# Decoder layer with differential self-attention, cross-attention and a feed-forward block

A Trainium2 kernel in raw Bass, and a series of changes to it. Each change is traced through the code, then its result is given.

The kernel takes 16 batches through one decoder layer. Every engine walks the same list `ORDER`, and the shift of a step (1, 0 or -1) decides whether an iteration runs it for the next, the present or the previous batch. Operands are split into a high and a low part, and `product` sums three matmuls per block into PSUM. `ps_b` has two slots, assigned by `batch_order` in `SLOT_B`, while `ps_f` is one bank that several products use in turn. Order between engines comes mainly from semaphores wrapped in `Signal`, whose `at(batch, key)` turns a step into a count, and from each engine's own program order.

## The inputs

The reference program's inputs, by name, type and shape:

~~~text
x: float32 [16, 256, 512]
ctx_2048: float32 [16, 256, 512]
L0_attn_Wq: float32 [512, 512]
L0_attn_Wk: float32 [512, 512]
L0_attn_Wv: float32 [512, 512]
L0_attn_Wo: float32 [512, 512]
L0_attn_lambda_q1: float32 [16]
L0_attn_lambda_k1: float32 [16]
L0_attn_lambda_q2: float32 [16]
L0_attn_lambda_k2: float32 [16]
L0_attn_subln_weight: float32 [32]
L0_xattn_Wq: float32 [256, 256]
L0_xattn_bq: float32 [256]
L0_xattn_Wk: float32 [256, 256]
L0_xattn_bk: float32 [256]
L0_xattn_Wv: float32 [256, 256]
L0_xattn_bv: float32 [256]
L0_xattn_Wo: float32 [256, 256]
L0_xattn_bo: float32 [256]
L0_ffn_W_up: float32 [2048, 512]
L0_ffn_W_gate: float32 [2048, 512]
L0_ffn_W_down: float32 [512, 2048]
~~~

## The kernel

This version passes the check below. Parts that the changes do not touch are left out, as marked.

~~~python
from contextlib import ExitStack
import concourse.bass as bass
from concourse import mybir
f32, f16, f8 = mybir.dt.float32, mybir.dt.float16, mybir.dt.float8e4
ALU, ACT, AX = mybir.AluOpType, mybir.ActivationFunctionType, mybir.AxisListType
P = 128
NB, T, D = 16, 256, 512
TB, KB = T // P, D // P
HEADS = 16
HD = D // HEADS // 2
NM = 2 * HEADS
CH = T
HC = CH // HEADS
E = 2048
EB = E // P
EPS = 1e-5
Q_EPS = 1e-8
LAMBDA_INIT = 0.8 - 0.6 * 2.718281828459045 ** (-0.3 * 12)
SCALE = HD ** -0.5
W_UP = 256.0
P_SHIFT = 32.0
ROWS_A = 96
ROWS_B = 98
GROUPS = 8
GCOLS = 1024
CHUNK = 1024
A_ITEMS = {1: NM // GROUPS, 2: HEADS * KB // GROUPS}
CHUNKS = {1: NM // 2, 2: HEADS * 2}
PER_GROUP = {s: CHUNKS[s] // GROUPS for s in (1, 2)}
LOOK = {1: 2, 2: 2}
NG = 4
N32, NPH = 4, 4
AV_LAG = 3
D_PARTS = 4
def product_of(s):
    return {"QK": ("QKP", *s[1:], 1), "VV": ("VVP", *s[1:], 1), "OP2": ("OP2P", 0, 1),
            "UG": ("UGP", *s[1:], 1)}.get(s[0], (s[0] + "P", *s[1:]))
def batch_order():
    o, slot_b, state = [], {}, {"last": 1, "held": None}
    def put(shift, *steps):
        for s in steps:
            if s[0] == "S" or s[0] in B_PRODUCTS and s[2:] != (1,):
                slot = 1 - (state["last"] if state["held"] is None else state["held"])
                slot_b[s[:2] if s[0] in TWO_PARTS else s] = state["last"] = slot
                if s[0] in TWO_PARTS:
                    state["held"] = slot
            if s[0] in ("UG", "LN2"):
                state["held"] = None
            o.append((shift, s))
    def up_gate(e):
        put(-1, ("UG", e), *([("UL", e - 1)] if e >= 1 else []))
    def up_gate_product(e):
        put(-1, ("UGP", e, 0), ("UGP", e, 1))
    def attention(st, extra):
        n, per = CHUNKS[st], PER_GROUP[st]
        share = A_ITEMS[st] // per
        late = {}
        lag = AV_LAG + 2
        for c in range(n + lag):
            last = c - n
            if st == 2 and last >= 0:
                break
            g = c // per + LOOK[st]
            if c < n:
                put(0, ("S", st, c))
            if st == 1 and c == 0:
                put(-1, ("CAST", 2, CHUNKS[2] - 1), ("SUB", 2, CHUNKS[2] - 1))
            put(0, *late.pop(c, []))
            if c < n and g < GROUPS:
                at = g * A_ITEMS[st] + (c % per) * share
                put(0, *[("A", st, at + i) for i in range(share)])
                if c % per == per - 1:
                    put(0, ("TM", st, g))
                    late.setdefault(c + 1, []).append(("T", st, g))
            if 1 <= c <= n:
                put(0, ("CAST", st, c - 1), ("SUB", st, c - 1))
            if st == 1 and c < AV_LAG:
                put(-1, ("AV", 2, CHUNKS[2] - AV_LAG + c))
                if c == AV_LAG - 1:
                    put(-1, ("AVE", 2, CHUNKS[2] // 4 - 1))
            for shift, step in extra.get(c, []):
                put(shift, step)
            done = c - AV_LAG
            if 0 <= done < n:
                put(0, ("AV", st, done))
                if st == 1:
                    put(0, ("AVE", 1, done))
                    if done % 4 == 3:
                        late.setdefault(c + 1, []).append(("R1", done // 4))
                        late.setdefault(c + 2, []).append(("R1N", done // 4))
                elif done % 4 == 3:
                    put(0, ("AVE", 2, done // 4))
                    if done % 16 == 15:
                        late.setdefault(c + 1, []).append(("R2", done // 16))
    first, second = {}, {}
    def at(table, c, shift, *steps):
        table.setdefault(c, []).extend((shift, s) for s in steps)
    at(first, 0, 0, ("QKD", 1))
    at(first, 3, -1, ("R2", 1))
    at(first, 3, 0, ("V2P", 0))
    at(first, 4, -1, ("OTP",), ("OT",))
    at(first, 4, 0, ("V2", 0), ("V2P", 1))
    at(first, 5, -1, ("OP2P", 0, 0))
    at(first, 6, -1, ("OP2P", 0, 1), ("LN2",))
    at(first, 6, 0, ("V2", 1))
    at(first, 7, 0, ("K2P", 0))
    at(first, 7, -1, ("LN2N",))
    at(first, 8, 0, ("LOADX",), ("K2", 0))
    at(first, 8, -1, ("FTP",))
    at(first, 9, 0, ("K2P", 1))
    at(first, 9, -1, ("FT",))
    at(first, 10, 0, ("K2", 1))
    at(first, 10, -1, ("UGP", 0, 0))
    at(first, 11, -1, ("UGP", 0, 1))
    at(first, 12, -1, ("UG", 0))
    at(first, 13, -1, ("UGP", 1, 0))
    at(first, 14, -1, ("UGP", 1, 1))
    at(first, 15, -1, ("UG", 1), ("UL", 0))
    at(first, 17, -1, ("UGP", 2, 0), ("UGP", 2, 1))
    at(first, 19, -1, ("UG", 2), ("UL", 1))
    at(second, 0, 1, ("XT",))
    for p in range(D_PARTS):
        at(second, p, -1, ("DN", 0, p))
        at(second, 17 + p, -1, ("DN", 1, p))
    at(second, 4, -1, ("FV", 0))
    at(second, 19, -1, ("FN", 0))
    at(second, 21, -1, ("FV", 1), ("FN", 1))
    at(second, 3, 1, ("XS",), ("XC",))
    at(second, 6, 1, ("CS",))
    for j in range(KB):
        at(second, 5 + 3 * j, 1, ("QKP", j, 0))
        at(second, 6 + 3 * j, 1, ("QKP", j, 1))
        at(second, 7 + 3 * j, 1, ("QK", j))
    for tb in range(TB):
        at(second, 22 + 3 * tb, 1, ("VVP", tb, 0))
        at(second, 23 + 3 * tb, 1, ("VVP", tb, 1))
        at(second, 24 + 3 * tb, 1, ("VV", tb))
    at(second, 17, 1, ("QKD", 0))
    for g in range(LOOK[1]):
        for k in range(2):
            at(second, 24 + 2 * g + k, 1, *[("A", 1, g * A_ITEMS[1] + 2 * k + i) for i in range(2)])
        at(second, 25 + 2 * g, 1, ("TM", 1, g))
        at(second, 26 + 2 * g, 1, ("T", 1, g))
    attention(1, first)
    put(0, ("ATP",), ("AT",))
    up_gate_product(3)
    put(0, ("OPP",))
    up_gate(3)
    put(0, ("LN1",))
    up_gate_product(4)
    put(0, ("LN1N",))
    up_gate(4)
    up_gate_product(5)
    put(0, ("X1",), ("Q2P",))
    up_gate(5)
    put(0, ("Q2",))
    up_gate_product(6)
    up_gate(6)
    for g in range(LOOK[2]):
        put(0, *[("A", 2, g * A_ITEMS[2] + i) for i in range(A_ITEMS[2])])
        put(0, ("TM", 2, g))
        if g == 0:
            up_gate_product(7)
            up_gate(7)
            put(-1, ("UL", EB // 2 - 1))
        put(0, ("T", 2, g))
    attention(2, second)
    return o, slot_b
B_PRODUCTS = ("ATP", "OPP", "Q2P", "OTP", "OP2P", "FTP", "UGP")
TWO_PARTS = ("OP2P", "UGP")
ORDER, SLOT_B = batch_order()
SHIFT = {s: shift for shift, s in ORDER}
assert len(SHIFT) == len(ORDER)
OWN = [s for shift in (1, 0, -1) for sh, s in ORDER if sh == shift]
RING_B = list(SLOT_B)
RING_F = [s for _, s in ORDER if s[0] in ("QKP", "VVP", "DN") and s[2] == 0 or s[0] in ("V2P", "K2P")]
RING_A = [s for s in OWN if s[0] in ("A", "T")]
AV_RING = [s for s in OWN if s[0] == "AVE"]
SUMS = [("R1", q) for q in range(4)] + [("R2", h) for h in range(2)]
assert len(RING_A) % 2 == 0 and len(SUMS) % 2 == 0
LINKS = {"TM": 1, "R1": 6, "R2": 1, "LN1": 2, "LN2": 2, "UG": 1, "FV": 2}
def item_of(s):
    return s[:2] if s[0] in TWO_PARTS else s
def item_before(ring, slots, it, s):
    n, looped = ring.index(s), not isinstance(it, int)
    def shift_of(t):
        return SHIFT[t] if t in SHIFT else SHIFT[(*t, 0)]
# ... lines 188 to 197 left out
def cast_on_act(st, c):
    return c < 10 if st == 1 else c % 4 != 1
def sub_on_pool(st, c):
    return c % 4 != 3 if c < (10 if st == 1 else 24) else c % 2 == 0
def sums_item(ave):
    _, st, i = ave
    return ("R1", i // 4) if st == 1 else ("R2", i // 4)
class Signal:
    def __init__(self, sem, keys, step=1, base=0):
        self.sem, self.step, self.keys, self.base = sem, step, list(keys), base
        self.place = {k: n + 1 for n, k in enumerate(self.keys)}
        assert len(self.place) == len(self.keys)
    def at(self, batch, key):
        return batch * (len(self.keys) * self.step) + (self.place[key] * self.step + self.base)
def decoder_kernel(nc, xT, x, ctx_in, wa, wx, w_ffn, sub_w, lam_in, b_qk, b_v, b_o, out):
    ctx = ExitStack()
    with ctx:
        def sb(name, shape, dt):
            return ctx.enter_context(nc.sbuf_tensor(name, shape, dt))
        def sem(name):
            return ctx.enter_context(nc.semaphore(name))
# ... lines 219 to 283 left out
        ps_a = ctx.enter_context(nc.psum_tensor("ps_a", [P, 2, 512], f32))
        ps_b = ctx.enter_context(nc.psum_tensor("ps_b", [P, 2, 1024], f32))
        ps_v = ctx.enter_context(nc.psum_tensor("ps_v", [P, 512], f32))
        ps_f = ctx.enter_context(nc.psum_tensor("ps_f", [P, 512], f32))
        slot_a = {s: n % 2 for n, s in enumerate(RING_A)}
        def bank_a(s):
            return ps_a[:, slot_a[s], :]
        def bank_b(s):
            return ps_b[:, SLOT_B[item_of(s)], :]
        def keys(*kinds):
            return [s for s in OWN if s[0] in kinds]
# ... lines 295 to 312 left out
        a_free = Signal(sem("a_free"), RING_A)
        scores_full = Signal(sem("scores_full"), chunks)
        b_full = Signal(sem("b_full"), [("ATP",), ("OPP",), ("Q2P",), ("OTP",), ("OP2P", 0, 1)])
        proj_full = Signal(sem("proj_full"), [s for s in keys("QKP", "VVP") if s[2] == 1])
        ctx_full = Signal(sem("ctx_full"), keys("V2P", "K2P"))
        exp_done = Signal(sem("exp_done"), chunks)
        av_full = Signal(sem("av_full"), keys("AV"))
        av_free = Signal(sem("av_free"), AV_RING)
        sums_read = Signal(sem("sums_read"), SUMS)
        hi_done = Signal(sem("hi_done"), keys("AT", "X1", "Q2", "OT"))
        lo_done = Signal(sem("lo_done"), keys("AT", "X1", "Q2", "OT"))
        x_hi = Signal(sem("x_hi"), keys("XS", "CS", "QK", "VV"))
        x_lo = Signal(sem("x_lo"), keys("XS", "CS"))
        vv_lo = Signal(sem("vv_lo"), keys("VV"))
        qk_lo = Signal(sem("qk_lo"), keys("QK"))
        ctx_hi = Signal(sem("ctx_hi"), keys("V2", "K2"))
        ctx_lo = Signal(sem("ctx_lo"), keys("V2", "K2"))
        ctx_value = Signal(sem("ctx_value"), keys("V2", "K2"))
        full_done = Signal(sem("full_done"), keys("Q2"))
        y_done = Signal(sem("y_done"), [("LN1",), ("LN2",)])
        cast_act = Signal(sem("cast_act"), [s for s in keys("CAST") if cast_on_act(*s[1:])])
        cast_dve = Signal(sem("cast_dve"), [s for s in keys("CAST") if not cast_on_act(*s[1:])])
        sub_pool = Signal(sem("sub_pool"), [s for s in keys("SUB") if sub_on_pool(*s[1:])])
        sub_dve = Signal(sem("sub_dve"), [s for s in keys("SUB") if not sub_on_pool(*s[1:])])
        max_split = Signal(sem("max_split"), keys("TM"))
        ms_done = Signal(sem("ms_done"), keys("R1"))
        rms_done = Signal(sem("rms_done"), keys("R1"))
# ... lines 340 to 358 left out
        flink = Signal(sem("flink"), [(s, k) for s in keys("UG", "FV") for k in range(LINKS[s[0]])])
        def cast_of(st, c):
            return (cast_act if cast_on_act(st, c) else cast_dve), ("CAST", st, c)
        def sub_of(st, c):
            return (sub_pool if sub_on_pool(st, c) else sub_dve), ("SUB", st, c)
        def b_release(item):
            taken = (item[0][:-1], *item[1:])
            return {"S": (exp_done, item), "OPP": (y_done, ("LN1",)), "OP2P": (y_done, ("LN2",)),
                    "Q2P": (full_done, taken), "FTP": (fx_lo, taken), "UGP": (hid_done, item[1:2] and item[1])}\
                .get(item[0], (lo_done, taken))
        def f_release(item):
            taken = (item[0][:-1], item[1])
            return {"DN": (fy_done, item[1]), "V2P": (ctx_value, taken), "K2P": (ctx_value, taken), "QKP": (qk_lo, taken)}\
                .get(item[0], (vv_lo, taken))
        def wait_last(eng, signal, batch, key):
            if not isinstance(batch, int) or batch > 0:
                eng.wait_ge(signal.sem, signal.at(batch - 1, key))
        def chunk_index(st, c):
            return c if st == 1 else CHUNKS[1] + c
        def chunk_before(st, c, n):
            i = chunk_index(st, c) - n
            if i < 0:
                i += len(chunks)
                return (chunks[i][1], chunks[i][2]), False
            return (chunks[i][1], chunks[i][2]), True
        def up_of(s):
            return bank_b(product_of(s)).rearrange("p (j w t) -> p j w t", j=2, w=2)[:, :, 0, :]
        def gate_of(s):
            return bank_b(product_of(s)).rearrange("p (j w t) -> p j w t", j=2, w=2)[:, :, 1, :]
        block = ctx.enter_context(nc.Block())
        def run(eng, step):
            def iteration(it):
                for shift, s in ORDER:
                    if not isinstance(it, int) or 0 <= it + shift < NB:
                        step(it + shift, s)
            iteration(-1)
            iteration(0)
            with eng.Fori(1, NB - 1) as it:
                iteration(it)
            iteration(NB - 1)
            iteration(NB)
        @block.sync
        def _(sp):
# ... lines 402 to 414 left out
            def step(b, s):
                if s[0] == "XT":
                    if not isinstance(b, int) or b >= 2:
                        sp.wait_ge(hid_lo.sem, hid_lo.at(b - 2, EB // 2 - 1))
                    else:
                        wait_last(sp, x_lo, b, ("CS",))
                    sp.dma_start(stage.rearrange("p (k t) -> p k t", k=KB), xT[b, :, :, :]).then_inc(xt_in.sem, 16)
                elif s[0] == "XC":
                    sp.wait_ge(x_lo.sem, x_lo.at(b, ("XS",)))
                    sp.dma_start(stage.rearrange("p (k t) -> p k t", k=TB),
                                 ctx_in[b, :, :].rearrange("(k p) t -> p k t", p=P)).then_inc(ctx_loaded.sem, 16)
                elif s[0] == "LOADX":
                    wait_last(sp, norm_done, b, ("LN2",))
                    sp.dma_start(xr, x[b, :, :].rearrange("(k p) t -> p k t", p=P)).then_inc(x_in.sem, 16)
                elif s[0] == "QKD":
                    i = s[1]
                    if not isinstance(b, int) or b > 0:
                        wait_last(sp, scores_full, b, ("S", 2, (i + 1) * CHUNKS[2] // 2 - 1))
                    elif i == 0:
                        sp.wait_ge(s_set_pool, 7)
                    sp.wait_ge(qk_lo.sem, qk_lo.at(b, ("QK", 2 * i + 1)))
                    for which, op in ((0, q_op), (1, k_op)):
                        for r, half in enumerate((qk_h, qk_l, qk_h, qk_l) if which == 0 else (qk_h, qk_l, qk_l, qk_h)):
                            src = half[:, i * 1024:(i + 1) * 1024].rearrange("p (c w t) -> p c w t", c=2, w=2)
                            sp.dma_start(op[16 * r:16 * r + 16, i * 4096:(i + 1) * 4096], src[:, :, which, :])\
                                .then_inc(ops1_in[i].sem, 16)
                elif s[0] == "Q2":
                    sp.wait_ge(hi_done.sem, hi_done.at(b, s))
                    sp.wait_ge(lo_done.sem, lo_done.at(b, s))
                    for r, half in enumerate((qk_h, qk_l, qk_h, qk_l)):
                        sp.dma_start(q_op[16 * r:16 * r + 16, :], half[:, 0:1024].rearrange("p (c t) -> p c t", c=2))\
                            .then_inc(ops2_in.sem, 16)
                elif s[0] == "AT":
                    sp.wait_ge(scores_full.sem, scores_full.at(b, ("S", 1, CHUNKS[1] - 1)))
                    sp.wait_ge(ctx_lo.sem, ctx_lo.at(b, ("K2", 1)))
                    for r, half in enumerate((qk_h, qk_l, qk_l, qk_h)):
                        sp.dma_start(k_op[16 * r:16 * r + 16, :], half[:, 1024:2048].rearrange("p (c t) -> p c t", c=2))\
                            .then_inc(ops2_in.sem, 16)
                elif s[0] == "T":
                    st, g = s[1], s[2]
                    sp.wait_ge(a_free.sem, a_free.at(b, s))
                    sp.dma_start(q_op[96:98, g * GCOLS:(g + 1) * GCOLS], mrow[:, g % NG, :])\
# ... lines 457 to 464 left out
        def _(pe):
# ... lines 466 to 470 left out
            def product(dst, lhs, rhs, blocks, n):
                for k in blocks:
                    (lh, ll), (rh, rl) = lhs(k), rhs(k)
                    for j, (a, c) in enumerate(((lh, rh), (lh, rl), (ll, rh))):
                        last = pe.matmul(dst, a, c, start=k == 0 and j == 0, stop=k == n - 1 and j == 2)
                return last
            def b_slot(b, s):
                before = item_before(RING_B, SLOT_B, b - SHIFT[s], item_of(s))
                if before:
                    signal, key = b_release(before[0])
                    pe.wait_ge(signal.sem, signal.at(before[1], key))
            def f_slot(b, s):
                before = item_before(RING_F, None, b - SHIFT[s], s)
                if before:
                    signal, key = f_release(before[0])
                    pe.wait_ge(signal.sem, signal.at(before[1], key))
            def a_slot(b, s):
                n = RING_A.index(s)
                if n >= 2:
                    pe.wait_ge(a_free.sem, a_free.at(b, RING_A[n - 2]))
                else:
                    wait_last(pe, a_free, b, RING_A[n - 2])
            def take_wait(dst):
                pe.matmul(dst, ident16[:, :], ident16[:, 0:1], start=True, stop=True)
            def step(b, s):
# ... lines 496 to 500 left out
                if kind == "QKP":
                    j, w = s[1], s[2]
                    if w == 0:
                        f_slot(b, s)
                        if j == 0:
                            pe.wait_ge(x_lo.sem, x_lo.at(b, ("XS",)))
                    last = product(ps_f[:, w * T:(w + 1) * T],
                                   lambda k: (wa_h[:, w, k, j * P:(j + 1) * P], wa_l[:, w, k, j * P:(j + 1) * P]),
# ... lines 509 to 520 left out
                elif kind == "V2P":
                    f_slot(b, s)
                    if s[1] == 0:
                        pe.wait_ge(x_lo.sem, x_lo.at(b, ("CS",)))
                    for i in range(2):
                        tb = 2 * s[1] + i
# ... lines 527 to 537 left out
                elif kind in ("Q2P", "OP2P"):
                    w, src = (0, ("X1",)) if kind == "Q2P" else (3, ("OT",))
                    if kind == "Q2P" or s[2] == 0:
                        pe.wait_ge(lo_done.sem, lo_done.at(b, src))
                        pe.wait_ge(hi_done.sem, hi_done.at(b, src))
                    for ob in range(TB) if kind == "Q2P" else (s[2],):
                        last = product(dst[:, ob * 512:(ob + 1) * 512],
# ... lines 545 to 566 left out
                elif kind == "T":
                    st, g = s[1], s[2]
                    a_slot(b, s)
                    pe.wait_ge(max_split.sem, max_split.at(b, ("TM", st, g)))
                    pe.transpose(bank_a(s).bitcast(f16)[0:16, 0:P], mhl[:, g % NG, :], ident16[:, :])\
                        .then_inc(a_full.sem, 1)
# ... lines 573 to 588 left out
                                             q_op[0:ROWS_B, h * D:(h + 1) * D], start=True, stop=True)
                    last.then_inc(scores_full.sem, 1)
                elif kind == "AV":
                    st, c = s[1], s[2]
                    first = st == 1 or c % 4 == 0
                    if first:
                        n = AV_RING.index(("AVE", st, c if st == 1 else c // 4))
                        if n >= 1:
                            pe.wait_ge(av_free.sem, av_free.at(b, AV_RING[n - 1]))
                        else:
                            wait_last(pe, av_free, b, AV_RING[-1])
                    if c == 0:
                        signal, key = (vv_lo, ("VV", TB - 1)) if st == 1 else (ctx_lo, ("V2", 1))
                        pe.wait_ge(signal.sem, signal.at(b, key))
                    signal, key = cast_of(st, c)
                    pe.wait_ge(signal.sem, signal.at(b, key))
                    signal, key = sub_of(st, c)
                    pe.wait_ge(signal.sem, signal.at(b, key))
                    buf = chunk_index(st, c) % NPH
                    start = first
                    for j in range(2):
                        for tb in range(TB if st == 1 else KB):
                            for kb in range(TB if st == 1 else 1):
                                for part in (prob_hi, prob_lo):
                                    if st == 1:
# ... lines 614 to 629 left out
                elif kind == "OPP":
                    pe.wait_ge(lo_done.sem, lo_done.at(b, ("AT",)))
                    pe.wait_ge(hi_done.sem, hi_done.at(b, ("AT",)))
                    for tb in range(TB):
                        last = product(dst[:, tb * 512:(tb + 1) * 512],
# ... lines 635 to 644 left out
                elif kind == "FTP":
                    pe.wait_ge(norm_done.sem, norm_done.at(b, ("LN2",)))
                    for k in range(KB):
                        for tb in range(TB):
# ... lines 649 to 668 left out
                elif kind == "DN":
                    tb, p = s[1], s[2]
                    n = EB // D_PARTS
                    if p == 0:
                        f_slot(b, s)
                        if tb == 0:
                            pe.wait_ge(hid_hi.sem, hid_hi.at(b, EB // 2 - 1))
                            pe.wait_ge(hid_lo.sem, hid_lo.at(b, EB // 2 - 1))
                        take_wait(ps_f[:, 0:1])
                    for e in range(p * n, (p + 1) * n):
# ... lines 679 to 686 left out
        def _(act):
# ... lines 688 to 699 left out
            def cast_chunk(eng, b, st, c):
                eng.wait_ge(exp_done.sem, exp_done.at(b, ("S", st, c)))
                before, same = chunk_before(st, c, NPH)
                if same:
                    eng.wait_ge(av_full.sem, av_full.at(b, ("AV", *before)))
                else:
                    wait_last(eng, av_full, b, ("AV", *before))
                i = chunk_index(st, c)
                return eng.activation(prob_hi[i % NPH], prob32[i % N32], ACT.Copy)
            def step(b, s):
                kind = s[0]
                if kind in ("XS", "CS"):
                    signal, dst = (xt_in, fx_h) if kind == "XS" else (ctx_loaded, ctx_h)
                    act.wait_ge(signal.sem, signal.at(b, "x"))
                    act.activation(dst[:, :], stage, ACT.Copy).then_inc(x_hi.sem, 1)
                elif kind == "QK":
# ... lines 716 to 724 left out
                elif kind in ("V2", "K2"):
                    j = s[1]
                    act.wait_ge(ctx_value.sem, ctx_value.at(b, s))
                    if s == ("K2", 0):
                        act.wait_ge(ops1_in[1].sem, ops1_in[1].at(b, "x"))
# ... lines 730 to 735 left out
                elif kind == "Q2":
                    act.wait_ge(full_done.sem, full_done.at(b, s))
                    act.activation(qk_h[:, 0:1024], work, ACT.Copy).then_inc(hi_done.sem, 1)
                elif kind in ("AT", "OT"):
                    act.wait_ge(b_full.sem, b_full.at(b, product_of(s)))
                    act.activation(act_h[:, :], bank_b(product_of(s)), ACT.Copy).then_inc(hi_done.sem, 1)
                elif kind == "X1":
                    act.wait_ge(norm_done.sem, norm_done.at(b, ("LN1",)))
# ... lines 744 to 786 left out
        def _(pool):
# ... lines 788 to 802 left out
            pool.memset(k_op[96:98, :], -1.0).then_inc(s_set_pool, 1)
            def step(b, s):
                if s[0] == "SUB" and sub_on_pool(*s[1:]):
                    st, c = s[1], s[2]
                    signal, key = cast_of(st, c)
                    pool.wait_ge(signal.sem, signal.at(b, key))
                    i = chunk_index(st, c)
                    pool.tensor_tensor(prob_lo[i % NPH], prob32[i % N32], prob_hi[i % NPH], ALU.subtract)\
# ... lines 811 to 824 left out
        def _(dve):
            steps = [0]
            def setup_step(ins):
                steps[0] += 1
                ins.then_inc(s_set, 1)
                dve.wait_ge(s_set, steps[0])
            dve.wait_ge(s_set_act, 1)
# ... lines 832 to 843 left out
            chain = [0]
            def chained(ins):
                chain[0] += 1
                ins.then_inc(s_chain, 1)
                dve.wait_ge(s_chain, chain[0])
            chained(dve.tensor_tensor(lam[:, 0, :, :], lam[:, 0, :, :], lam[:, 1, :, :], ALU.mult))
# ... lines 850 to 868 left out
            setup_step(dve.memset(msq[:, :], 1.0))
            def linked(b, s, k, ins, signal=None):
                signal = signal or link
                ins.then_inc(signal.sem, 1)
                dve.wait_ge(signal.sem, signal.at(b, (s, k)))
            def layer_norm(b, s, k0, src, part, blocks, signal, ready):
                for tb in blocks:
                    last = dve.bn_stats(stats[:, part, tb, :], src[:, tb, :])
                linked(b, s, k0, last, signal)
                dve.memset(wait_col[:, part:part + 1], 0.0)
                for tb in blocks:
                    last = dve.bn_aggr(mv[:, part, tb, :], stats[:, part, tb, :])
                linked(b, s, k0 + 1, last, signal)
                dve.tensor_scalar(var[:, part, blocks[0]:blocks[-1] + 1], mv[:, part, blocks[0]:blocks[-1] + 1, 1],
                                  EPS, None, ALU.add).then_inc(ready.sem, 1)
            def block_norm(b, s):
                item = ("OPP",) if s[0] == "LN1" else ("OP2P", 0, 1)
                dve.wait_ge(b_full.sem, b_full.at(b, item))
                for tb in range(TB):
                    last = dve.scalar_tensor_tensor(out=xr[:, tb, :], in0=bank_b(item)[:, tb * 512:(tb + 1) * 512],
                                                    scalar=1 / W_UP, in1=xr[:, tb, :], op0=ALU.mult, op1=ALU.add)
                last.then_inc(y_done.sem, 1)
                dve.wait_ge(y_done.sem, y_done.at(b, s))
                layer_norm(b, s, 0, xr, 0, (0, 1), norm_link, var_done)
            def block_scale(b, s):
                dve.wait_ge(rstd_done.sem, rstd_done.at(b, (s[0][:-1],)))
                if s[0] == "LN2N":
                    wait_last(dve, stored, b, 1)
                dst = xr if s[0] == "LN1N" else x2
                for tb in range(TB):
                    last = dve.tensor_scalar(dst[:, tb, :], xr[:, tb, :], mv[:, 0, tb, 0:1], rstd[:, 0, tb:tb + 1],
                                             ALU.subtract, ALU.mult)
                last.then_inc(norm_done.sem, 1)
            def attn_heads(q):
                return attn.rearrange("p (t h e) -> p t h e", t=TB, h=HEADS)[:, :, 4 * q:4 * q + 4, :]
            def step(b, s):
                kind = s[0]
                if kind in ("XS", "CS", "QK", "VV"):
                    dve.wait_ge(x_hi.sem, x_hi.at(b, s))
                    if kind == "XS":
                        ins = dve.tensor_tensor(fx_l[:, :], stage, fx_h[:, :], ALU.subtract)
                    elif kind == "CS":
                        ins = dve.tensor_tensor(ctx_l[:, :], stage, ctx_h[:, :], ALU.subtract)
                    elif kind == "QK":
                        cols = slice(s[1] * 512, (s[1] + 1) * 512)
                        ins = dve.scalar_tensor_tensor(out=qk_l[:, cols], in0=ps_f[:, :], scalar=1 / W_UP,
                                                       in1=qk_h[:, cols], op0=ALU.mult, op1=ALU.subtract)
                    else:
                        rows = slice(s[1] * HEADS, (s[1] + 1) * HEADS)
                        ins = dve.scalar_tensor_tensor(out=v1[:, rows, 0:32], in0=ps_f[:, :].rearrange("p (h e) -> p h e", e=32),
                                                       scalar=1 / W_UP, in1=v1[:, rows, 32:64], op0=ALU.mult, op1=ALU.subtract)
                    ins.then_inc({"QK": qk_lo, "VV": vv_lo}.get(kind, x_lo).sem, 1)
                elif kind in ("V2", "K2"):
                    j = s[1]
                    value = work[:, j * 512:(j + 1) * 512]
                    if kind == "V2":
                        wait_last(dve, attn_done, b, ("R2", 1))
                    else:
                        dve.wait_ge(ctx_lo.sem, ctx_lo.at(b, ("V2", j)))
                    dve.wait_ge(ctx_full.sem, ctx_full.at(b, product_of(s)))
                    if kind == "V2":
                        ins = dve.scalar_tensor_tensor(
                            out=value.rearrange("p (k n) -> p k n", k=2), in0=ps_f[:, :].rearrange("p (k n) -> p k n", k=2),
                            scalar=1 / W_UP, in1=bv_row[:, :].unsqueeze(1).to_broadcast([P, 2, CH]),
                            op0=ALU.mult, op1=ALU.add)
                    else:
                        ins = dve.tensor_scalar(value, ps_f[:, :], 1 / W_UP, b_qk_sb[:, TB + j:TB + j + 1], ALU.mult, ALU.add)
                    ins.then_inc(ctx_value.sem, 1)
                    dve.wait_ge(ctx_hi.sem, ctx_hi.at(b, s))
                    if kind == "V2":
# ... lines 939 to 941 left out
                    else:
                        cols = slice(1024 + j * 512, 1536 + j * 512)
                        ins = dve.tensor_tensor(qk_l[:, cols], value, qk_h[:, cols], ALU.subtract)
                    ins.then_inc(ctx_lo.sem, 1)
                elif kind in ("AT", "OT", "X1", "Q2"):
                    if kind == "Q2":
# ... lines 948 to 952 left out
                        last.then_inc(full_done.sem, 1)
                    dve.wait_ge(hi_done.sem, hi_done.at(b, s))
                    if kind == "Q2":
                        ins = dve.tensor_tensor(qk_l[:, 0:1024], work, qk_h[:, 0:1024], ALU.subtract)
                    elif kind in ("AT", "OT"):
                        ins = dve.tensor_tensor(act_l[:, :], bank_b(product_of(s)), act_h[:, :], ALU.subtract)
                    else:
                        ins = dve.tensor_tensor(act_l[:, :], xr.rearrange("p b n -> p (b n)"), act_h[:, :], ALU.subtract)
                    ins.then_inc(lo_done.sem, 1)
                    if kind == "X1":
                        dve.wait_ge(lo_done.sem, lo_done.at(b, s))
                        for tb in range(TB):
                            dve.tensor_scalar(xr[:, tb, :], xr[:, tb, :], b_o_sb[:, tb:tb + 1], None, ALU.add)
# ... lines 966 to 974 left out
                elif kind == "TM":
                    st, g = s[1], s[2]
                    dve.wait_ge(a_free.sem, a_free.at(b, ("A", st, (g + 1) * A_ITEMS[st] - 1)))
                    linked(b, s, 0, dve.tensor_scalar(mhl[:, g % NG, 0:8], mcol[:, g % NG, :], -P_SHIFT, None, ALU.add), split_link)
                    dve.scalar_tensor_tensor(out=mhl[:, g % NG, 8:16], in0=mcol[:, g % NG, :], scalar=-P_SHIFT,
# ... lines 980 to 992 left out
                        wait_last(dve, av_full, b, ("AV", *before))
                    i = chunk_index(st, c)
                    dve.tensor_copy(prob_hi[i % NPH], prob32[i % N32]).then_inc(cast_dve.sem, 1)
                elif kind == "SUB" and not sub_on_pool(*s[1:]):
                    st, c = s[1], s[2]
                    signal, key = cast_of(st, c)
                    dve.wait_ge(signal.sem, signal.at(b, key))
                    i = chunk_index(st, c)
                    dve.tensor_tensor(prob_lo[i % NPH], prob32[i % N32], prob_hi[i % NPH], ALU.subtract)\
                        .then_inc(sub_dve.sem, 1)
                elif kind == "R1":
                    q = s[1]
                    if q <= 1:
                        dve.wait_ge(ctx_lo.sem, ctx_lo.at(b, ("K2" if q else "V2", 1)))
                    dve.wait_ge(av_free.sem, av_free.at(b, ("AVE", 1, 4 * q + 3)))
                    src = sums[:, SUMS.index(s) % 2, 0:1040].rearrange("p (r e) -> p r e", e=65)
                    r = rec[:, 0:16]
                    odd = r.rearrange("p (h two t) -> p h two t", h=4, two=2)[:, :, 1, :]
                    avr = av.rearrange("p (r e) -> p r e", e=32)
                    linked(b, s, 0, dve.reciprocal(r, src[:, :, 64]))
                    linked(b, s, 1, dve.tensor_scalar(odd, odd, nlam, None, ALU.mult))
                    dve.tensor_tensor(avr, src[:, :, 0:32], src[:, :, 32:64], ALU.add).then_inc(sums_read.sem, 1)
                    dve.wait_ge(sums_read.sem, sums_read.at(b, s))
                    linked(b, s, 2, dve.tensor_tensor(avr, avr, r.unsqueeze(2).to_broadcast([P, 16, 32]), ALU.mult))
                    pair = av.rearrange("p (h two t e) -> p t h two e", h=4, two=2, t=TB)
                    dst = attn_heads(q)
# ... lines 1019 to 1029 left out
                elif kind == "R2":
                    half = s[1]
                    if half == 0:
                        dve.wait_ge(lo_done.sem, lo_done.at(b, ("Q2",)))
                    else:
                        dve.wait_ge(attn_done.sem, attn_done.at(b, ("R2", 0)))
                    dve.wait_ge(av_free.sem, av_free.at(b, ("AVE", 2, 4 * half + 3)))
                    src = sums[:, SUMS.index(s) % 2, :].rearrange("p (r e) -> p r e", e=33)
                    r = rec[:, :]
# ... lines 1039 to 1055 left out
                elif kind == "UG":
# ... lines 1057 to 1060 left out
                    elif not isinstance(b, int) or b < NB - 1:
                        dve.wait_ge(x_lo.sem, x_lo.at(b + 1, ("CS",)))
                    linked(b, s, 0, dve.scalar_tensor_tensor(out=hid32[:, e % 2, :, :], in0=tanh_b[:, :, :], scalar=1.0,
                                                             in1=up_of(s), op0=ALU.add, op1=ALU.mult), flink)
# ... lines 1065 to 1072 left out
                elif kind == "FV":
                    tb = s[1]
                    dve.wait_ge(down_full.sem, down_full.at(b, tb))
                    dve.scalar_tensor_tensor(out=x2[:, tb, :], in0=ps_f[:, :], scalar=down_sc, in1=x2[:, tb, :],
                                             op0=ALU.mult, op1=ALU.add).then_inc(fy_done.sem, 1)
                    dve.wait_ge(fy_done.sem, fy_done.at(b, tb))
                    layer_norm(b, s, 0, x2, 1, (tb,), flink, fvar_done)
                elif kind == "FN":
# ... lines 1081 to 1085 left out
def kernel(**inputs):
# ... lines 1087 to 1090 left out
    def rows_first(w):
        wt = w.T
        n = wt.shape[0] // P
        return np.ascontiguousarray(wt.reshape(n, P, wt.shape[1]).transpose(1, 0, 2)).reshape(P, -1)
    def channel_order(matrices):
        order = np.empty((matrices // 8, HD, 8), np.int64)
        for cb in range(matrices // 8):
            for j in range(8):
                m = (cb // 2) * 16 + j * 2 + cb % 2
                order[cb, :, j] = m * HD + np.arange(HD)
        return order.reshape(-1)
    c1, c2 = channel_order(NM), channel_order(HEADS)
    L, X = "L0_attn_", "L0_xattn_"
    arrays = {
# ... lines 1105 to 1113 left out
        "sub_w": np.tile(a[L + "subln_weight"], P // 32).reshape(P, 1),
# ... lines 1115 to 1120 left out
    args = [nc.dram_tensor(f"in_{k}", v.shape, f32, kind="ExternalInput").ap() for k, v in arrays.items()]
    args.append(nc.dram_tensor("out_0", (NB, T, D), f32, kind="ExternalOutput").ap())
# ... lines 1123 to 1126 left out
~~~

## The check

Each version is built for the chip and then run in the instruction-level simulator with its race detector on. The run must end, and the outputs must be finite and agree with the reference within bounds. A version can fail by a data race (a PSUM bank conflict among them), a semaphore race, a deadlock, NaN or inf, wrong values, a read of memory that it has not written, or a refusal by the build. The simulator fills memory that was never written with NaN and refuses most reads of bytes that still belong to an earlier tile.

## Change 1, to the kernel above

~~~diff
--- before.py
+++ after.py
@@ -1002,8 +1002,8 @@
                         .then_inc(sub_dve.sem, 1)
                 elif kind == "R1":
                     q = s[1]
-                    if q <= 1:
-                        dve.wait_ge(ctx_lo.sem, ctx_lo.at(b, ("K2" if q else "V2", 1)))
+                    if q == 0:
+                        dve.wait_ge(ctx_lo.sem, ctx_lo.at(b, ("K2", 1)))
                     dve.wait_ge(av_free.sem, av_free.at(b, ("AVE", 1, 4 * q + 3)))
                     src = sums[:, SUMS.index(s) % 2, 0:1040].rearrange("p (r e) -> p r e", e=65)
                     r = rec[:, 0:16]
~~~

In `R1`, the DVE now waits on `ctx_lo` once, at `q == 0` for `("K2", 1)`, instead of for `("V2", 1)` at `q == 0` and `("K2", 1)` at `q == 1`. Two things are to be checked: whether the DVE reaches the step that increments `ctx_lo` for `("K2", 1)` before `("R1", 0)`, and whether every later `R1` stays ordered behind the `K2` accesses to `work`.

`ctx_lo` has the keys `("V2", 0)`, `("V2", 1)`, `("K2", 0)` and `("K2", 1)`, so for batch 0 the new wait asks for a count of 4. The increments are `ins.then_inc(ctx_lo.sem, 1)`, at the end of the DVE's own `V2` and `K2` steps. In `attention(1, first)`, `done` = 3 falls at `c` = 6, so `late` emits `("R1", 0)` at `c` = 7. The `V2` steps stand at `c` = 4 and 6, the `K2` steps at 8 and 10, all with shift 0.

On reaching `("R1", 0)` the DVE has raised `ctx_lo` to 2. The two missing increments lie in its own later steps, and the wait keeps it from them. The Activation engine stops in turn at `("K2", 0)`: `ctx_value.at(b, s)` is 3 there, and that third increment is also the DVE's.

The later `R1` steps stand at `c` = 11, 15 and 19. A count that never falls orders them behind `K2`, but the DVE does not get past the first. The engine waits on itself.

Verdict: it deadlocks.

Result: the version deadlocked.

~~~text
DeadlockException: Deadlock detected!
simulate(): machine quiescent with 17 timeline(s) still parked — deadlock:
  core 0 I-7058: parked on SemWait { wait: SyncWait { sync_type: semaphore, id: 140, ant_name: Some("ctx_value"), wait_mode: sem_ge_imm, wait_value: Some(3), wait_reg: None }, receive_overhead_ns: 4 }
  core 0 I-782: parked on SemWait { wait: SyncWait { sync_type: semaphore, id: 123, ant_name: Some("a_free"), wait_mode: sem_ge_imm, wait_value: Some(28), wait_reg: None }, receive_overhead_ns: 12 }
  core 0 I-8453: parked on SemWait { wait: SyncWait { sync_type: semaphore, id: 148, ant_name: Some("ms_done"), wait_mode: sem_ge_imm, wait_value: Some(1), wait_reg: None }, receive_overhead_ns: 35 }
[cut]
~~~

## Change 2, to the kernel above

~~~diff
--- before.py
+++ after.py
@@ -322,8 +322,7 @@
         hi_done = Signal(sem("hi_done"), keys("AT", "X1", "Q2", "OT"))
         lo_done = Signal(sem("lo_done"), keys("AT", "X1", "Q2", "OT"))
         x_hi = Signal(sem("x_hi"), keys("XS", "CS", "QK", "VV"))
-        x_lo = Signal(sem("x_lo"), keys("XS", "CS"))
-        vv_lo = Signal(sem("vv_lo"), keys("VV"))
+        x_lo = Signal(sem("x_lo"), keys("XS", "CS", "VV"))
         qk_lo = Signal(sem("qk_lo"), keys("QK"))
         ctx_hi = Signal(sem("ctx_hi"), keys("V2", "K2"))
         ctx_lo = Signal(sem("ctx_lo"), keys("V2", "K2"))
@@ -369,7 +368,7 @@
         def f_release(item):
             taken = (item[0][:-1], item[1])
             return {"DN": (fy_done, item[1]), "V2P": (ctx_value, taken), "K2P": (ctx_value, taken), "QKP": (qk_lo, taken)}\
-                .get(item[0], (vv_lo, taken))
+                .get(item[0], (x_lo, taken))
         def wait_last(eng, signal, batch, key):
             if not isinstance(batch, int) or batch > 0:
                 eng.wait_ge(signal.sem, signal.at(batch - 1, key))
@@ -598,7 +597,7 @@
                         else:
                             wait_last(pe, av_free, b, AV_RING[-1])
                     if c == 0:
-                        signal, key = (vv_lo, ("VV", TB - 1)) if st == 1 else (ctx_lo, ("V2", 1))
+                        signal, key = (x_lo, ("VV", TB - 1)) if st == 1 else (ctx_lo, ("V2", 1))
                         pe.wait_ge(signal.sem, signal.at(b, key))
                     signal, key = cast_of(st, c)
                     pe.wait_ge(signal.sem, signal.at(b, key))
@@ -917,7 +916,7 @@
                         rows = slice(s[1] * HEADS, (s[1] + 1) * HEADS)
                         ins = dve.scalar_tensor_tensor(out=v1[:, rows, 0:32], in0=ps_f[:, :].rearrange("p (h e) -> p h e", e=32),
                                                        scalar=1 / W_UP, in1=v1[:, rows, 32:64], op0=ALU.mult, op1=ALU.subtract)
-                    ins.then_inc({"QK": qk_lo, "VV": vv_lo}.get(kind, x_lo).sem, 1)
+                    ins.then_inc((qk_lo if kind == "QK" else x_lo).sem, 1)
                 elif kind in ("V2", "K2"):
                     j = s[1]
                     value = work[:, j * 512:(j + 1) * 512]
~~~

The semaphore `vv_lo` is removed, and the `VV` steps now increment `x_lo`, whose keys become `XS`, `CS` and `VV`. Two things are to be checked: whether the DVE completes `XS`, `CS` and `VV` in the order of the keys of `x_lo` in every batch, and whether the default of `f_release` and the first `AV` wait name the `x_lo` count that covers the needed `VV`.

`keys` takes its steps from `OWN`, which keeps the order of `ORDER` within a shift. `XS` stands at `c` = 3 of `second`, `CS` at 6, `VV` at 24 and 27, all with shift 1, so their places in `x_lo` are 1, 2, 3 and 4. Each increments `x_lo` once on the DVE, and `QK` still goes to `qk_lo`. The Trainium skill, "PSUM — Partial Sum Buffer", calls the VectorE queue strict FIFO, and batches follow each other by iteration. Counts therefore arrive in key order, four per batch, and waits on `XS` and `CS` rise to 4b+1 and 4b+2 through `at`.

`RING_F` holds `QKP`, `VVP`, `DN`, `V2P` and `K2P`. The table in `f_release` names all but `VVP`, so the default gets `taken` = `("VV", tb)`, count 4b+3 or 4b+4. `("VV", 0)` at 24 stands ahead of `("VVP", 1, 0)` at 25, and `("VV", 1)` at 27 ahead of the next iteration's `("V2P", 0)`.

The first `AV` asks for `("VV", TB - 1)`, 4b+4. That count needs both writes of `v1`, which stand one iteration earlier.

Verdict: it passes the check.

Result: the version passed the check.

## Change 3, on top of change 2

~~~diff
--- before.py
+++ after.py
@@ -1001,8 +1001,8 @@
                         .then_inc(sub_dve.sem, 1)
                 elif kind == "R1":
                     q = s[1]
-                    if q <= 1:
-                        dve.wait_ge(ctx_lo.sem, ctx_lo.at(b, ("K2" if q else "V2", 1)))
+                    if q == 0:
+                        dve.wait_ge(ctx_lo.sem, ctx_lo.at(b, ("K2", 1)))
                     dve.wait_ge(av_free.sem, av_free.at(b, ("AVE", 1, 4 * q + 3)))
                     src = sums[:, SUMS.index(s) % 2, 0:1040].rearrange("p (r e) -> p r e", e=65)
                     r = rec[:, 0:16]
~~~

The two `ctx_lo` waits in `R1`, for `("V2", 1)` at `q == 0` and `("K2", 1)` at `q == 1`, become one wait for `("K2", 1)` at `q == 0`. Two things are to be checked: whether the `R1` steps after the first remain ordered behind the last `K2` use of `work`, and whether `("K2", 1)` stands ahead of `("R1", 0)` in the DVE's order.

The `R1` steps stand at `c` = 7, 11, 15 and 19 of `attention(1, first)`, and the DVE runs them in that order. `ctx_lo` for `("K2", 1)` is raised after the subtraction that reads `value`, a slice of `work`. A count seen at `q == 0` never falls, so a DVE that has passed that wait has every later `R1` behind both `K2` steps. The first place holds.

For batch 0 the wait asks for 4, the place of `("K2", 1)` after `("V2", 0)`, `("V2", 1)` and `("K2", 0)`. These four increments come from the DVE's own steps: `V2` at `c` = 4 and 6, `K2` at 8 and 10. `("R1", 0)` is emitted from `late` at 7.

The DVE therefore arrives with `ctx_lo` at 2, and the increments to 3 and 4 stand behind the wait in its own program. The Activation engine cannot help: in `("K2", 0)` it waits for the third `ctx_value`, which the DVE gives in that same later step. The DVE waits on itself, and the machine stops.

Verdict: it deadlocks.

Result: the version deadlocked.

~~~text
DeadlockException: Deadlock detected!
simulate(): machine quiescent with 17 timeline(s) still parked — deadlock:
  core 0 I-7050: parked on SemWait { wait: SyncWait { sync_type: semaphore, id: 139, ant_name: Some("ctx_value"), wait_mode: sem_ge_imm, wait_value: Some(3), wait_reg: None }, receive_overhead_ns: 4 }
  core 0 I-780: parked on SemWait { wait: SyncWait { sync_type: semaphore, id: 123, ant_name: Some("a_free"), wait_mode: sem_ge_imm, wait_value: Some(28), wait_reg: None }, receive_overhead_ns: 12 }
  core 0 I-8445: parked on SemWait { wait: SyncWait { sync_type: semaphore, id: 147, ant_name: Some("ms_done"), wait_mode: sem_ge_imm, wait_value: Some(1), wait_reg: None }, receive_overhead_ns: 35 }
[cut]
~~~

## Change 4, to the kernel above

~~~diff
--- before.py
+++ after.py
@@ -439,9 +439,11 @@
                             sp.dma_start(op[16 * r:16 * r + 16, i * 4096:(i + 1) * 4096], src[:, :, which, :])\
                                 .then_inc(ops1_in[i].sem, 16)
                 elif s[0] == "Q2":
-                    sp.wait_ge(hi_done.sem, hi_done.at(b, s))
-                    sp.wait_ge(lo_done.sem, lo_done.at(b, s))
-                    for r, half in enumerate((qk_h, qk_l, qk_h, qk_l)):
+                    for r, half in ((0, qk_h), (2, qk_h), (1, qk_l), (3, qk_l)):
+                        if r == 0:
+                            sp.wait_ge(hi_done.sem, hi_done.at(b, s))
+                        elif r == 1:
+                            sp.wait_ge(lo_done.sem, lo_done.at(b, s))
                         sp.dma_start(q_op[16 * r:16 * r + 16, :], half[:, 0:1024].rearrange("p (c t) -> p c t", c=2))\
                             .then_inc(ops2_in.sem, 16)
                 elif s[0] == "AT":
~~~

The `Q2` step on the sync engine now copies both `qk_h` groups into `q_op` after `hi_done`, and both `qk_l` groups after a later `lo_done` wait. Two things are to be checked: whether `hi_done` with the earlier waits orders the first copies behind the last read of the old `q_op`, and whether each row group and the total on `ops2_in` are as before.

The score matmuls read `q_op`, and the sync engine's `AT` step stands ahead of `Q2` in `ORDER`. There it waits for `scores_full.at(b, ("S", 1, CHUNKS[1] - 1))`, chunk 15, the last of stage 1. The increment sits on that chunk's last matmul, and the Trainium skill, "TensorE: Matmul & The Clock Gate", has matmuls complete in program order. So the old `q_op` is read before any `Q2` copy is issued, without help from `lo_done`. The first two copies read `qk_h[:, 0:1024]`, written by the activation that raises `hi_done` to 4b+3, and they are issued behind that wait.

The pairs are `r` = 0 and 2 with `qk_h`, 1 and 3 with `qk_l`. Rows 0–15 and 32–47 thus get the high part, rows 16–31 and 48–63 the low part, as the former `enumerate` gave.

The `lo_done` wait stands before `r` = 1, behind the DVE's write of `qk_l`, and covers `r` = 3 too. Four copies add 64 to `ops2_in`; with the 64 of `AT` a batch still adds 128.

Verdict: it passes the check.

Result: the version passed the check.
